# A change to a kernel

A Trainium2 kernel in raw Bass. Each change is traced through the code before it is run; then its result is given, and at the end why.

## The kernel

This version passes the check below.

~~~python
from contextlib import ExitStack
import numpy as np
import concourse.bass as bass
from concourse import mybir
F32 = mybir.dt.float32
F32R = mybir.dt.float32r
I32 = mybir.dt.int32
I16 = mybir.dt.int16
ALU = mybir.AluOpType
ACT = mybir.ActivationFunctionType
P = 128
BATCH, DIM, FIELDS = 512, 128, 26
TILES = BATCH // P
SLOTS = FIELDS + 1
HALF = (SLOTS - 1) // 2
ETS = SLOTS + 1
H1, H2 = 512, 256
ONEHOT = [2, 4, 6, 13, 14, 17, 18, 23, 24, 5, 8]
CHUNKS = [8, 8, 8, 8, 8, 8, 8, 8, 8, 10, 10]
NOH = len(ONEHOT)
CH_MAX = max(CHUNKS)
ROW_COLS = CH_MAX
GATHERED = [f for f in range(FIELDS) if f not in ONEHOT]
GROUP = [4, 4, 4, 3]
GROUPS = len(GROUP)
GROUP_AT = [sum(GROUP[:i]) for i in range(GROUPS + 1)]
DENSE_SLOT = 1
SET_SLOT = [0, 2, 4, 6, 8, 10]
GATHERED_SLOT = 12
assert GROUP_AT[-1] == len(GATHERED) and SLOTS % 2 == 1
RAWS = 3
SETS = [[0], [1, 2], [3, 4], [5, 6], [7, 8], [9, 10]]
SET_COUNT = len(SETS)
def unit_columns(u):
    n = [CHUNKS[j] for j in SETS[u // 2]]
    half, rest = min(n) // 2, (min(n) + max(n)) // 2
    cs = [*range(half), *range(min(n), rest)] if u % 2 == 0 else [*range(half, min(n)), *range(rest, max(n))]
    return [(c, s) for c in cs for s in range(len(n)) if c < n[s]]
UNITS = 2 * SET_COUNT
COLS = [unit_columns(u) for u in range(UNITS)]
COLS_MAX = max(len(q) for q in COLS)
MARKS = [[(c, [x for x, _ in q].index(c), [s for x, s in q if x == c][0], [x for x, _ in q].count(c))
          for c in sorted({x for x, _ in q})] for q in COLS]
TURN_BANKS = 3
PARTS = 8
ACT_MARKS = [1, 1, 0, 1, 1, 0, 1, 0, 1, 1, 1, 1]
ACT_AT = [3, 3, 3, 3, 3, 3, 3, 3, 3, 3, 4, 4]
def by_act(u, m):
    return ACT_AT[u] <= m < ACT_AT[u] + ACT_MARKS[u]
DVE_MARKS = [len(MARKS[u]) - ACT_MARKS[u] for u in range(UNITS)]
NEAR = SLOTS - HALF
ZCH = 3
ZF = SLOTS // ZCH
ZK = ZF * HALF
AHEAD = ZF + HALF
BLK = 32
QUADS = P // BLK
NT1, NT2 = H1 // P, H2 // P
def slot_fields():
    at = {DENSE_SLOT: 0}
    for slot, fields in zip(SET_SLOT, SETS):
        at.update({slot + s: 1 + ONEHOT[j] for s, j in enumerate(fields)})
    at.update({GATHERED_SLOT + k: 1 + f for k, f in enumerate(GATHERED)})
    return [at[slot] for slot in range(SLOTS)]
def w1_pair_rows():
    of = slot_fields()
    rows = []
    for f in range(SLOTS):
        for step in range(1, HALF + 1):
            a, b = sorted((of[f], of[(f + step) % SLOTS]))
            if a == 0:
                rows.append(DIM + b - 1)
            else:
                i, j = a - 1, b - 1
                rows.append(DIM + FIELDS + i * FIELDS - i * (i + 1) // 2 + j - i - 1)
    return rows
def dlrm_tower(nc, ids, ids_oh, dense_t, oh_tables, tables, w1_pairs, w1_dense, w2, w3, b1, b2, ident, rows, out):
    ctx = ExitStack()
    with ctx:
        def sb(name, shape, dt=F32):
            return ctx.enter_context(nc.sbuf_tensor(name, shape, dt))
        def psum(name, shape):
            return ctx.enter_context(nc.psum_tensor(name, shape, F32))
        def sem(name):
            return ctx.enter_context(nc.semaphore(name))
        ids_sb = sb("ids_sb", [P, TILES * FIELDS], I32)
        ids_bc = sb("ids_bc", [P, NOH, BATCH], I16)
        ident_sb = sb("ident_sb", [P, P])
        rows_sb = sb("rows_sb", [P, 2 * ROW_COLS + 1])
        raw = sb("raw", [P, RAWS, COLS_MAX * DIM])
        hi = sb("hi", [P, 2, COLS_MAX * DIM], F32R)
        lo = sb("lo", [P, 2, COLS_MAX * DIM], F32R)
        onehot = sb("onehot", [P, 2, COLS_MAX * BATCH], F32R)
        dist = sb("dist", [P, 2 * BATCH])
        vecs = sb("vecs", [P, BATCH, ETS])
        dense = sb("dense", [P, BATCH])
        got = sb("got", [P, TILES, len(GATHERED), DIM])
        zfull = sb("zfull", [P, SLOTS + HALF, BLK])
        pairs = sb("pairs", [P, SLOTS, HALF])
        zt = sb("zt", [ZK, ZCH, P])
        w1p_sb = sb("w1p_sb", [ZK, ZCH, H1])
        w1d_sb = sb("w1d_sb", [P, 2, H1])
        w2_sb = sb("w2_sb", [P, NT1, H2])
        w3_sb = sb("w3_sb", [P, NT2])
        b1_sb = sb("b1_sb", [P, NT1])
        b2_sb = sb("b2_sb", [P, NT2])
        h1 = sb("h1", [P, NT1, P])
        h2 = sb("h2", [P, NT2, BATCH])
        y_sb = sb("y_sb", [P, TILES])
        turn_ps = [psum(f"turn_ps{i}", [P, 512]) for i in range(TURN_BANKS)]
        gram_banks = psum("gram_ps", [P, 2, 512])
        gram_ps = gram_banks[:].rearrange("p s (b g) -> p (s b) g", g=BLK)
        zt_ps = psum("zt_ps", [P, 512])
        h1_banks = psum("h1_ps", [P, 2, 512])
        h1_ps = [h1_banks[:, i, :] for i in range(2)]
        set_banks = [gram_banks, h1_banks]
        h1_at = [h1_ps] * (TILES - 1) + [turn_ps[1:3]]
        h2_at = [[banks[m][:, 0:P] for m in range(NT2)] for banks in h1_at]
        y_ps = zt_ps[:, ZCH * P:ZCH * P + TILES]
        zt0_ps = turn_ps[0][0:ZK, 0:P]
        ids_in = sem("ids_in")
        rows_in = sem("rows_in")
        bc_in = [sem(f"bc_in{k}") for k in range(SET_COUNT)]
        table_in = [sem(f"table_in{u}") for u in range(UNITS)]
        table0_in = sem("table0_in")
        ident_in = sem("ident_in")
        dense_in = sem("dense_in")
        weights_in = sem("weights_in")
        dense_moved = sem("dense_moved")
        gathered = [[sem(f"gathered{t}_{i}") for i in range(GROUPS)] for t in range(TILES)]
        hi_ready = sem("hi_ready")
        lo_ready = sem("lo_ready")
        oh_dve = sem("oh_dve")
        dist_ready = sem("dist_ready")
        oh_act = sem("oh_act")
        looked_up = sem("looked_up")
        fixed_ready = sem("fixed_ready")
        turned = sem("turned")
        vecs_moved = sem("vecs_moved")
        gram_done = sem("gram_done")
        z_ready = sem("z_ready")
        near_ready = sem("near_ready")
        pairs_ready = sem("pairs_ready")
        zt_done = sem("zt_done")
        zt_ready = sem("zt_ready")
        zt0_ready = sem("zt0_ready")
        w1_summed = sem("w1_summed")
        h1_done = sem("h1_done")
        h1a_ready = sem("h1a_ready")
        h1b_ready = sem("h1b_ready")
        h2_done = sem("h2_done")
        h2_ready = sem("h2_ready")
        h2_far_ready = sem("h2_far_ready")
        y_done = sem("y_done")
        y_ready = sem("y_ready")
        out_done = sem("out_done")
        def walk(f0, f1):
            z = zfull[:]
            return bass.AP(z.tensor, z.offset + BLK + (BLK + 1) * f0, [z.ap[0], [BLK + 1, f1 - f0], [BLK, HALF]])
        def width(u):
            return len(COLS[u]) * DIM
        def dve_marks(u, m):
            return sum(DVE_MARKS[:u]) + sum(not by_act(u, i) for i in range(m))
        def act_marks(u, m):
            return sum(ACT_MARKS[:u]) + sum(by_act(u, i) for i in range(m))
        def mark_of(u, q):
            return [c for c, _, _, _ in MARKS[u]].index(COLS[u][q][0])
        def columns(u, m):
            c, q, s, n = MARKS[u][m]
            j = SETS[u // 2][s]
            there = onehot[:, u % 2, q * BATCH:(q + n) * BATCH].rearrange("p (n b) -> p n b", n=n)
            return there, ids_bc[:, j:j + n, :]
        block = ctx.enter_context(nc.Block())
        @block.sync
        def _(sp):
            half = width(0) // 2
            sp.dma_start(ids_bc[:, 0:len(SETS[0]), :], ids_oh[0:len(SETS[0])].rearrange("(o j) b -> o j b", o=1).to_broadcast(
                [P, len(SETS[0]), BATCH])).then_inc(bc_in[0], 16)
            sp.dma_start(raw[:, 0, 0:half], oh_tables[0][:, 0:half]).then_inc(table0_in, 16)
            sp.dma_start(raw[:, 0, half:width(0)], oh_tables[0][:, half:]).then_inc(table_in[0], 16)
            for u in range(1, UNITS):
                if u >= RAWS:
                    sp.wait_ge(lo_ready, u - RAWS + 1)
                sp.dma_start(raw[:, u % RAWS, 0:width(u)], oh_tables[u]).then_inc(table_in[u], 16)
                if u == 1:
                    sp.dma_start(ident_sb[:], ident).then_inc(ident_in, 16)
                if u % 2 == 1 and u < UNITS - 1:
                    k = u // 2 + 1
                    j, n = SETS[k][0], len(SETS[k])
                    sp.dma_start(ids_bc[:, j:j + n, :], ids_oh[j:j + n].rearrange("(o j) b -> o j b", o=1).to_broadcast(
                        [P, n, BATCH])).then_inc(bc_in[k], 16)
            sp.dma_start(dense[:], dense_t).then_inc(dense_in, 16)
            for there, here in ((w1p_sb, w1_pairs), (w1d_sb, w1_dense), (w2_sb, w2), (w3_sb, w3), (b1_sb, b1), (b2_sb, b2)):
                sp.dma_start(there[:], here).then_inc(weights_in, 16)
            sp.wait_ge(y_ready, 1)
            sp.dma_start(out, y_sb[:]).then_inc(out_done, 16)
            sp.wait_ge(out_done, 16)
        @block.gpsimd
        def _(pool):
            pool.wait_ge(ids_in, 16)
            for t in range(TILES):
                for i, k in ((i, k) for i in range(GROUPS) for k in range(GROUP_AT[i], GROUP_AT[i + 1])):
                    at = t * FIELDS + GATHERED[k]
                    nc.gpsimd.indirect_dma_start(
                        out=got[:, t, k, :], out_offset=None, in_=tables[k],
                        in_offset=bass.IndirectOffsetOnAxis(ap=ids_sb[:, at:at + 1], axis=0),
                    ).then_inc(gathered[t][i], 16)
        @block.scalar
        def _(act):
            half = width(0) // 2
            act.dma_start(rows_sb[:], rows).then_inc(rows_in, 16)
            act.dma_start(ids_sb[:], ids).then_inc(ids_in, 16)
            def split(u):
                if u >= 2:
                    act.wait_ge(looked_up, u - 1)
                if u == 0:
                    act.wait_ge(table0_in, 16)
                    nc.scalar.activation(hi[:, 0, 0:half], raw[:, 0, 0:half], ACT.Copy).then_inc(hi_ready, 1)
                    act.wait_ge(table_in[0], 16)
                    nc.scalar.activation(hi[:, 0, half:width(0)], raw[:, 0, half:width(0)], ACT.Copy).then_inc(hi_ready, 1)
                else:
                    act.wait_ge(table_in[u], 16)
                    nc.scalar.activation(hi[:, u % 2, 0:width(u)], raw[:, u % RAWS, 0:width(u)], ACT.Copy).then_inc(hi_ready, 1)
            def mark(u):
                act.wait_ge(rows_in, 16)
                act.wait_ge(bc_in[u // 2], 16)
                for m in range(ACT_AT[u], ACT_AT[u] + ACT_MARKS[u]):
                    c, _, _, fields = MARKS[u][m]
                    there, row_numbers = columns(u, m)
                    far = dist[:, 0:fields * BATCH].rearrange("p (n b) -> p n b", n=fields)
                    n = act_marks(u, m)
                    if n > 0:
                        act.wait_ge(oh_act, n)
                    nc.scalar.activation(far, row_numbers, ACT.Square, bias=rows_sb[:, ROW_COLS + c:ROW_COLS + c + 1]
                                         ).then_inc(dist_ready, 1)
                    act.wait_ge(dist_ready, n + 1)
                    nc.scalar.activation(there, far, ACT.Relu, bias=rows_sb[:, 2 * ROW_COLS:], scale=-1.0
                                         ).then_inc(oh_act, 1)
            def move_looked_up(k, b0=0, b1=BATCH):
                act.wait_ge(looked_up, 2 * k + 2)
                at, n = SET_SLOT[k], len(SETS[k])
                nc.scalar.activation(vecs[:, b0:b1, at:at + n], set_banks[k % 2][:, 0:n, b0:b1].rearrange("d s b -> d b s"),
                                     ACT.Copy).then_inc(fixed_ready, 1)
            def move_group(t, i):
                act.wait_ge(turned, GROUPS * t + i + 1)
                nc.scalar.activation(
                    vecs[:, t * P:(t + 1) * P, GATHERED_SLOT + GROUP_AT[i]:GATHERED_SLOT + GROUP_AT[i + 1]],
                    turn_ps[(GROUPS * t + i) % TURN_BANKS][:, 0:GROUP[i] * P].rearrange("d (s b) -> d b s", s=GROUP[i]),
                    ACT.Copy).then_inc(vecs_moved, 1)
            def relu_h1a(t):
                act.wait_ge(h1_done, 2 * t + 1)
                for n in range(NT1 // 2):
                    nc.scalar.activation(h1[:, n, :], h1_at[t][0][:, n * P:(n + 1) * P], ACT.Relu,
                                         bias=b1_sb[:, n:n + 1]).then_inc(h1a_ready, 1)
            def relu_h2(t):
                act.wait_ge(h2_done, NT2 * t + 1)
                nc.scalar.activation(h2[:, 0, t * P:(t + 1) * P], h2_at[t][0], ACT.Relu, bias=b2_sb[:, 0:1]).then_inc(h2_ready, 1)
            def near_pairs(t):
                act.wait_ge(z_ready, 2 * t + 1)
                if t > 0:
                    act.wait_ge(zt_done, t)
                nc.scalar.activation(pairs[:, 0:NEAR, :], walk(0, NEAR), ACT.Copy).then_inc(near_ready, 1)
            split(0)
            mark(0)
            split(1)
            mark(1)
            split(2)
            mark(2)
            move_looked_up(0)
            split(3)
            mark(3)
            move_group(0, 0)
            split(4)
            mark(4)
            move_looked_up(1)
            split(5)
            mark(5)
            move_group(0, 1)
            split(6)
            mark(6)
            move_looked_up(2)
            move_group(0, 2)
            split(7)
            mark(7)
            move_group(0, 3)
            split(8)
            mark(8)
            move_looked_up(3)
            split(9)
            mark(9)
            move_group(1, 0)
            split(10)
            mark(10)
            move_looked_up(4)
            move_group(1, 1)
            split(11)
            mark(11)
            move_group(1, 2)
            move_looked_up(5, 0, P)
            move_looked_up(5, P, BATCH)
            move_group(1, 3)
            act.wait_ge(weights_in, 6 * 16)
            move_group(2, 0)
            near_pairs(0)
            move_group(2, 1)
            relu_h1a(0)
            near_pairs(1)
            relu_h2(0)
            move_group(2, 2)
            move_group(2, 3)
            relu_h1a(1)
            move_group(3, 0)
            near_pairs(2)
            move_group(3, 1)
            relu_h2(1)
            move_group(3, 2)
            move_group(3, 3)
            relu_h1a(2)
            act.wait_ge(z_ready, 2 * (TILES - 1) + 1)
            act.wait_ge(zt_done, TILES - 1)
            nc.scalar.activation(pairs[:, 0:ZF, :], walk(0, ZF), ACT.Copy).then_inc(near_ready, 1)
            act.wait_ge(z_ready, 2 * (TILES - 1) + 2)
            nc.scalar.activation(pairs[:, ZF:NEAR, :], walk(ZF, NEAR), ACT.Copy).then_inc(near_ready, 1)
            act.wait_ge(zt_done, TILES)
            nc.scalar.activation(zt[:, 0, :], zt0_ps, ACT.Copy).then_inc(zt0_ready, 1)
            relu_h2(2)
            relu_h1a(TILES - 1)
            relu_h2(TILES - 1)
            act.wait_ge(y_done, 1)
            nc.scalar.activation(y_sb[:], y_ps, ACT.Copy).then_inc(y_ready, 1)
        @block.vector
        def _(dve):
            dve.wait_ge(rows_in, 16)
            for u in range(UNITS):
                if u % 2 == 0:
                    dve.wait_ge(bc_in[u // 2], 16)
                if u >= 2:
                    dve.wait_ge(looked_up, u - 1)
                for m, (c, _, _, _) in enumerate(MARKS[u]):
                    if by_act(u, m):
                        continue
                    there, row_numbers = columns(u, m)
                    nc.vector.tensor_scalar(there, row_numbers, rows_sb[:, c:c + 1], None, ALU.is_equal).then_inc(oh_dve, 1)
                dve.wait_ge(hi_ready, u + 2)
                nc.vector.tensor_tensor(lo[:, u % 2, 0:width(u)], raw[:, u % RAWS, 0:width(u)],
                                        hi[:, u % 2, 0:width(u)], ALU.subtract).then_inc(lo_ready, 1)
            dve.wait_ge(dense_in, 16)
            nc.vector.tensor_copy(vecs[:, :, DENSE_SLOT], dense[:]).then_inc(dense_moved, 1)
            dve.wait_ge(weights_in, 6 * 16)
            nc.vector.tensor_tensor(w1d_sb[:, 0, :], w1d_sb[:, 0, :], w1d_sb[:, 1, :], ALU.add).then_inc(w1_summed, 1)
            def pair_products(t):
                dve.wait_ge(gram_done, t + 1)
                if t > 0:
                    dve.wait_ge(near_ready, t)
                    dve.wait_ge(pairs_ready, t)
                nc.vector.transpose(zfull[:, 0:SLOTS, :], gram_ps[:, :, 0:SLOTS].rearrange("q b g -> q g b")
                                    ).then_inc(z_ready, 1)
                nc.vector.transpose(zfull[:, SLOTS:, :], gram_ps[:, :, 0:HALF].rearrange("q b g -> q g b")
                                    ).then_inc(z_ready, 1)
                dve.wait_ge(z_ready, 2 * t + 2)
                if t > 0:
                    dve.wait_ge(zt_done, t)
                nc.vector.tensor_copy(pairs[:, NEAR:, :], walk(NEAR, SLOTS)).then_inc(pairs_ready, 1)
            def zt_copy(t):
                dve.wait_ge(zt_done, t + 1)
                if t > 0:
                    dve.wait_ge(h1_done, 2 * t)
                nc.vector.tensor_copy(zt[:].rearrange("k c b -> k (c b)"), zt_ps[0:ZK, 0:ZCH * P]
                                      ).then_inc(zt_ready, 1)
            def relu_h1b(t):
                dve.wait_ge(h1_done, 2 * t + 2)
                if t > 0:
                    dve.wait_ge(h2_done, NT2 * t)
                for n in range(NT1 // 2, NT1):
                    m = n - NT1 // 2
                    nc.vector.tensor_scalar(h1[:, n, :], h1_at[t][1][:, m * P:(m + 1) * P], b1_sb[:, n:n + 1], 0.0,
                                            ALU.add, ALU.max).then_inc(h1b_ready, 1)
            def relu_h2_far(t):
                dve.wait_ge(h2_done, NT2 * t + 2)
                nc.vector.tensor_scalar(h2[:, 1, t * P:(t + 1) * P], h2_at[t][1], b2_sb[:, 1:2], 0.0, ALU.add, ALU.max
                                        ).then_inc(h2_far_ready, 1)
            pair_products(0)
            zt_copy(0)
            relu_h1b(0)
            pair_products(1)
            relu_h2_far(0)
            zt_copy(1)
            relu_h1b(1)
            pair_products(2)
            relu_h2_far(1)
            zt_copy(2)
            relu_h1b(2)
            dve.wait_ge(gram_done, TILES)
            dve.wait_ge(near_ready, TILES - 1)
            dve.wait_ge(pairs_ready, TILES - 1)
            for row, g0, g1 in ((0, 0, AHEAD), (AHEAD, AHEAD, SLOTS), (SLOTS, 0, HALF)):
                nc.vector.transpose(zfull[:, row:row + g1 - g0, :], gram_ps[:, :, g0:g1].rearrange("q b g -> q g b")
                                    ).then_inc(z_ready, 1)
            dve.wait_ge(z_ready, 2 * (TILES - 1) + 3)
            dve.wait_ge(zt_done, TILES - 1)
            nc.vector.tensor_copy(pairs[:, NEAR:, :], walk(NEAR, SLOTS)).then_inc(pairs_ready, 1)
            dve.wait_ge(zt_done, TILES + 1)
            dve.wait_ge(h1_done, 2 * (TILES - 1))
            nc.vector.tensor_copy(zt[:, 1:, :].rearrange("k c b -> k (c b)"), zt_ps[0:ZK, P:ZCH * P]).then_inc(zt_ready, 1)
            relu_h2_far(2)
            relu_h1b(TILES - 1)
            relu_h2_far(TILES - 1)
        @block.tensor
        def _(pe):
            def look_up(u):
                banks = set_banks[u // 2 % 2]
                if u >= 4 and u % 2 == 0:
                    pe.wait_ge(fixed_ready, u // 2 - 1)
                for q, (c, s) in enumerate(COLS[u]):
                    m = mark_of(u, q)
                    if by_act(u, m):
                        pe.wait_ge(oh_act, act_marks(u, m) + 1)
                    else:
                        pe.wait_ge(oh_dve, dve_marks(u, m) + 1)
                    if q == 0:
                        pe.wait_ge(hi_ready, u + 2 if u > 0 else 1)
                    if u == 0 and q == len(COLS[0]) // 2:
                        pe.wait_ge(hi_ready, 2)
                    nc.tensor.matmul(banks[:, s, :], hi[:, u % 2, q * DIM:(q + 1) * DIM],
                                     onehot[:, u % 2, q * BATCH:(q + 1) * BATCH], start=(c == 0), stop=False)
                pe.wait_ge(lo_ready, u + 1)
                for q, (c, s) in enumerate(COLS[u]):
                    last = nc.tensor.matmul(banks[:, s, :], lo[:, u % 2, q * DIM:(q + 1) * DIM],
                                            onehot[:, u % 2, q * BATCH:(q + 1) * BATCH], start=False,
                                            stop=(c == CHUNKS[SETS[u // 2][s]] - 1))
                last.then_inc(looked_up, 1)
            def turn_group(t, i):
                n = GROUPS * t + i
                pe.wait_ge(gathered[t][i], 16 * GROUP[i])
                if n >= TURN_BANKS:
                    pe.wait_ge(vecs_moved, n + 1 - TURN_BANKS)
                for k in range(GROUP[i]):
                    last = nc.tensor.transpose(turn_ps[n % TURN_BANKS][:, k * P:(k + 1) * P], got[:, t, GROUP_AT[i] + k, :],
                                               ident_sb[:])
                last.then_inc(turned, 1)
            def gram(t, part=0, parts=1):
                if part == 0:
                    pe.wait_ge(vecs_moved, GROUPS * t + GROUPS)
                    if t > 0:
                        pe.wait_ge(z_ready, 2 * t)
                for b in range(BLK * part // parts, BLK * (part + 1) // parts):
                    for j in range(QUADS):
                        v = vecs[:, t * P + BLK * j + b, 0:SLOTS]
                        last = nc.tensor.matmul(gram_ps[BLK * j:BLK * j + SLOTS, b, 0:SLOTS], v, v,
                                                start=True, stop=True)
                if part == parts - 1:
                    last.then_inc(gram_done, 1)
            def turn_pairs(t, c0=0):
                pe.wait_ge(near_ready, t + 1 if c0 == 0 else t + 2)
                for c in range(c0, ZCH):
                    if ZF * (c + 1) > NEAR >= ZF * c:
                        pe.wait_ge(pairs_ready, t + 1)
                    last = nc.tensor.transpose(zt_ps[0:ZK, c * P:(c + 1) * P],
                                               pairs[:, ZF * c:ZF * (c + 1), :].rearrange("b f s -> b (f s)"),
                                               ident_sb[:])
                last.then_inc(zt_done, 1)
            def layer1_dense(t, parts=range(NT1)):
                for n in parts:
                    bank, col = h1_at[t][n // 2], (n % 2) * P
                    nc.tensor.matmul(bank[:, col:col + P], w1d_sb[:, 0, n * P:(n + 1) * P], dense[:, t * P:(t + 1) * P],
                                     start=(n % 2 == 0), stop=False, skip_group_check=True)
            def layer1_pairs(t, parts=range(NT1), c0=0):
                pe.wait_ge(zt_ready, t + 1)
                for n in parts:
                    bank, col = h1_at[t][n // 2], (n % 2) * P
                    for c in range(c0, ZCH):
                        last = nc.tensor.matmul(bank[:, col:col + P], w1p_sb[:, c, n * P:(n + 1) * P], zt[:, c, :],
                                                start=False, stop=(c == ZCH - 1), skip_group_check=True)
                    if n % 2 == 1:
                        last.then_inc(h1_done, 1)
            def layer2(t):
                for m in range(NT2):
                    for n in range(NT1):
                        if m == 0 and n == 0:
                            pe.wait_ge(h1a_ready, NT1 // 2 * (t + 1))
                        if m == 0 and n >= NT1 // 2:
                            pe.wait_ge(h1b_ready, NT1 // 2 * t + n - NT1 // 2 + 1)
                        last = nc.tensor.matmul(h2_at[t][m], w2_sb[:, n, m * P:(m + 1) * P],
                                                h1[:, n, :], start=(n == 0), stop=(n == NT1 - 1))
                    last.then_inc(h2_done, 1)
            def layer3(t):
                for m in range(NT2):
                    pe.wait_ge(h2_far_ready if m else h2_ready, t + 1)
                    last = nc.tensor.matmul(y_ps[:, t:t + 1], h2[:, m, t * P:(t + 1) * P], w3_sb[:, m:m + 1],
                                            start=(m == 0), stop=(m == NT2 - 1))
                if t == TILES - 1:
                    last.then_inc(y_done, 1)
            look_up(0)
            look_up(1)
            look_up(2)
            pe.wait_ge(ident_in, 16)
            turn_group(0, 0)
            look_up(3)
            look_up(4)
            turn_group(0, 1)
            look_up(5)
            turn_group(0, 2)
            look_up(6)
            turn_group(0, 3)
            look_up(7)
            look_up(8)
            turn_group(1, 0)
            look_up(9)
            turn_group(1, 1)
            look_up(10)
            turn_group(1, 2)
            look_up(11)
            turn_group(1, 3)
            pe.wait_ge(fixed_ready, SET_COUNT)
            pe.wait_ge(dense_moved, 1)
            gram(0, 0, PARTS)
            pe.wait_ge(weights_in, 6 * 16)
            pe.wait_ge(w1_summed, 1)
            gram(0, 1, PARTS)
            pe.wait_ge(fixed_ready, SET_COUNT + 1)
            layer1_dense(0, [0])
            gram(0, 2, PARTS)
            gram(0, 3, PARTS)
            layer1_dense(0, [1])
            gram(0, 4, PARTS)
            gram(0, 5, PARTS)
            layer1_dense(0, [2])
            gram(0, 6, PARTS)
            layer1_dense(0, [3])
            gram(0, 7, PARTS)
            turn_group(2, 0)
            turn_group(2, 1)
            gram(1, 0, PARTS)
            gram(1, 1, PARTS)
            turn_pairs(0)
            gram(1, 2, PARTS)
            gram(1, 3, PARTS)
            layer1_pairs(0, [0])
            gram(1, 4, PARTS)
            layer1_pairs(0, [1])
            gram(1, 5, PARTS)
            layer1_pairs(0, [2])
            gram(1, 6, PARTS)
            layer1_pairs(0, [3])
            gram(1, 7, PARTS)
            layer2(0)
            turn_group(2, 2)
            turn_pairs(1)
            turn_group(2, 3)
            gram(2, 0, PARTS)
            gram(2, 1, PARTS)
            pe.wait_ge(h2_ready, 1)
            pe.wait_ge(h2_far_ready, 1)
            layer1_dense(1, [0])
            gram(2, 2, PARTS)
            layer1_dense(1, [1])
            gram(2, 3, PARTS)
            layer1_dense(1, [2])
            gram(2, 4, PARTS)
            layer1_dense(1, [3])
            gram(2, 5, PARTS)
            layer1_pairs(1, [0])
            gram(2, 6, PARTS)
            layer1_pairs(1, [1])
            gram(2, 7, PARTS)
            layer1_pairs(1, [2, 3])
            turn_group(3, 0)
            layer2(1)
            turn_group(3, 1)
            turn_pairs(2)
            pe.wait_ge(h2_ready, 2)
            pe.wait_ge(h2_far_ready, 2)
            layer1_dense(2)
            turn_group(3, 2)
            layer1_pairs(2)
            turn_group(3, 3)
            layer3(0)
            layer3(1)
            gram(3, 0, PARTS)
            gram(3, 1, PARTS)
            layer1_dense(3, [0])
            gram(3, 2, PARTS)
            gram(3, 3, PARTS)
            layer1_dense(3, [1])
            gram(3, 4, PARTS)
            gram(3, 5, PARTS)
            layer1_dense(3, [2])
            gram(3, 6, PARTS)
            layer1_dense(3, [3])
            gram(3, 7, PARTS)
            layer2(2)
            pe.wait_ge(near_ready, TILES)
            nc.tensor.transpose(zt0_ps, pairs[:, 0:ZF, :].rearrange("b f s -> b (f s)"), ident_sb[:]).then_inc(zt_done, 1)
            turn_pairs(TILES - 1, 1)
            pe.wait_ge(zt0_ready, 1)
            for n in range(NT1):
                bank, col = h1_at[TILES - 1][n // 2], (n % 2) * P
                nc.tensor.matmul(bank[:, col:col + P], w1p_sb[:, 0, n * P:(n + 1) * P], zt[:, 0, :],
                                 start=False, stop=False, skip_group_check=True)
            layer1_pairs(TILES - 1, c0=1)
            layer3(2)
            layer2(TILES - 1)
            layer3(TILES - 1)
def kernel(**inputs):
    import concourse.bacc as bacc
    from concourse.bass_utils import run_bass_kernel_spmd
    a = {k: np.asarray(v) for k, v in inputs.items()}
    ids = a["ids"]
    w1 = a["W_top1"]
    row_of = (np.arange(P)[:, None] + P * np.arange(CH_MAX)[None, :]).astype(np.float32)
    rows = np.concatenate([row_of, -row_of, np.ones((P, 1), np.float32)], axis=1)
    arrays = {
        "ids": ids.reshape(P, TILES * FIELDS),
        "ids_oh": np.concatenate([ids[:, f].reshape(P, TILES).T.reshape(BATCH) for f in ONEHOT]).reshape(NOH, BATCH).astype(np.int16),
        "dense_t": a["r_dense_features"].reshape(P, TILES, DIM).transpose(2, 1, 0).reshape(DIM, BATCH),
        "w1_pairs": w1[w1_pair_rows()].reshape(ZCH, ZK, H1).transpose(1, 0, 2),
        "w1_dense": np.stack([w1[:DIM], w1[-DIM:]], axis=1),
        "w2": a["W_top2"].reshape(NT1, P, H2).transpose(1, 0, 2),
        "w3": a["W_top3"].reshape(NT2, P).T,
        "b1": a["b_top1"].reshape(NT1, P).T,
        "b2": a["b_top2"].reshape(NT2, P).T,
        "ident": np.eye(P, dtype=np.float32),
        "rows": rows,
    }
    padded = [np.concatenate([a[f"tbl_{f}"], np.zeros((n * P - len(a[f"tbl_{f}"]), DIM), np.float32)])
              for f, n in zip(ONEHOT, CHUNKS)]
    for u in range(UNITS):
        arrays[f"oh_{u}"] = np.concatenate([padded[SETS[u // 2][s]][c * P:(c + 1) * P] for c, s in COLS[u]], axis=1)
    for f in GATHERED:
        arrays[f"tbl_{f}"] = a[f"tbl_{f}"]
    arrays = {k: np.ascontiguousarray(v) for k, v in arrays.items()}
    nc = bacc.Bacc("TRN2", target_bir_lowering=False, num_devices=1)
    d = {k: nc.dram_tensor(k, v.shape, mybir.dt.from_np(v.dtype), kind="ExternalInput").ap()
         for k, v in arrays.items()}
    y = nc.dram_tensor("y", (BATCH, 1), F32, kind="ExternalOutput").ap()
    dlrm_tower(nc, d["ids"], d["ids_oh"], d["dense_t"], [d[f"oh_{u}"] for u in range(UNITS)],
               [d[f"tbl_{f}"] for f in GATHERED], d["w1_pairs"], d["w1_dense"], d["w2"], d["w3"],
               d["b1"], d["b2"], d["ident"], d["rows"], y.rearrange("(p t) o -> p (t o)", t=TILES))
    r = run_bass_kernel_spmd(nc, [arrays], core_ids=[0])
    return r.results[0]["y"]
~~~

## The check

Each version is built for the chip and then run in the instruction-level simulator with its race detector on. The run must end, and the outputs must be finite and agree with the reference within bounds. A version can fail by a data race, a semaphore race, a deadlock, NaN or inf, wrong values, a read of memory that it has not written, or a refusal by the build. The simulator fills memory that was never written with NaN and refuses most reads of bytes that still belong to an earlier tile. The race detector takes semaphore waits and drains, with what follows from them, as order. Queue order serves between TensorE's matmuls and transposes, except in the row-tile case below; on another engine it does not order a compute instruction's write after an earlier compute instruction's read, whatever the distance. It also counts as data races, when nothing orders them, two engines on one PSUM bank and 32-partition quadrant, reads included; two matmuls from different row tiles of one tiling mode into one bank and quadrant; and two Pool instructions in which different Q7 cores both read or both write the same 16 partitions, the cores being counted from each operand's start partition. A wait on an engine's compute instruction covers its earlier compute instructions. Most reads of SBUF or PSUM bytes last written under another tensor's name are refused, padding included.

## Change 1, to the kernel above

~~~diff
--- before.py
+++ after.py
@@ -15,21 +15,21 @@
 HALF = (SLOTS - 1) // 2
 ETS = SLOTS + 1
 H1, H2 = 512, 256
-ONEHOT = [2, 4, 6, 13, 14, 17, 18, 23, 24, 5, 8]
-CHUNKS = [8, 8, 8, 8, 8, 8, 8, 8, 8, 10, 10]
+ONEHOT = [2, 4, 6, 13, 14, 17, 18, 23, 24, 5, 8, 9]
+CHUNKS = [8, 8, 8, 8, 8, 8, 8, 8, 8, 10, 10, 10]
 NOH = len(ONEHOT)
 CH_MAX = max(CHUNKS)
 ROW_COLS = CH_MAX
 GATHERED = [f for f in range(FIELDS) if f not in ONEHOT]
-GROUP = [4, 4, 4, 3]
+GROUP = [4, 4, 3, 3]
 GROUPS = len(GROUP)
 GROUP_AT = [sum(GROUP[:i]) for i in range(GROUPS + 1)]
-DENSE_SLOT = 1
+DENSE_SLOT = 23
 SET_SLOT = [0, 2, 4, 6, 8, 10]
-GATHERED_SLOT = 12
+GROUP_SLOT = [12, 16, 20, 24]
 assert GROUP_AT[-1] == len(GATHERED) and SLOTS % 2 == 1
 RAWS = 3
-SETS = [[0], [1, 2], [3, 4], [5, 6], [7, 8], [9, 10]]
+SETS = [[0, 1], [2, 3], [4, 5], [6, 7], [8, 9], [10, 11]]
 SET_COUNT = len(SETS)
 def unit_columns(u):
     n = [CHUNKS[j] for j in SETS[u // 2]]
@@ -42,8 +42,9 @@
 MARKS = [[(c, [x for x, _ in q].index(c), [s for x, s in q if x == c][0], [x for x, _ in q].count(c))
           for c in sorted({x for x, _ in q})] for q in COLS]
 TURN_BANKS = 3
+PAUSES = (39, 41, 51)
 PARTS = 8
-ACT_MARKS = [1, 1, 0, 1, 1, 0, 1, 0, 1, 1, 1, 1]
+ACT_MARKS = [0, 1, 1, 1, 1, 0, 1, 1, 1, 1, 1, 1]
 ACT_AT = [3, 3, 3, 3, 3, 3, 3, 3, 3, 3, 4, 4]
 def by_act(u, m):
     return ACT_AT[u] <= m < ACT_AT[u] + ACT_MARKS[u]
@@ -60,7 +61,7 @@
     at = {DENSE_SLOT: 0}
     for slot, fields in zip(SET_SLOT, SETS):
         at.update({slot + s: 1 + ONEHOT[j] for s, j in enumerate(fields)})
-    at.update({GATHERED_SLOT + k: 1 + f for k, f in enumerate(GATHERED)})
+    at.update({GROUP_SLOT[i] + k: 1 + GATHERED[GROUP_AT[i] + k] for i in range(GROUPS) for k in range(GROUP[i])})
     return [at[slot] for slot in range(SLOTS)]
 def w1_pair_rows():
     of = slot_fields()
@@ -104,8 +105,8 @@
         w3_sb = sb("w3_sb", [P, NT2])
         b1_sb = sb("b1_sb", [P, NT1])
         b2_sb = sb("b2_sb", [P, NT2])
-        h1 = sb("h1", [P, NT1, P])
-        h2 = sb("h2", [P, NT2, BATCH])
+        h1 = sb("h1", [P, 2, NT1, P])
+        h2 = dist[:].rearrange("p (m b) -> p m b", m=NT2)
         y_sb = sb("y_sb", [P, TILES])
         turn_ps = [psum(f"turn_ps{i}", [P, 512]) for i in range(TURN_BANKS)]
         gram_banks = psum("gram_ps", [P, 2, 512])
@@ -114,8 +115,10 @@
         h1_banks = psum("h1_ps", [P, 2, 512])
         h1_ps = [h1_banks[:, i, :] for i in range(2)]
         set_banks = [gram_banks, h1_banks]
-        h1_at = [h1_ps] * (TILES - 1) + [turn_ps[1:3]]
-        h2_at = [[banks[m][:, 0:P] for m in range(NT2)] for banks in h1_at]
+        h1_at = [[h1_ps[t % 2][:, n * P:(n + 1) * P] for n in range(NT1)] for t in range(TILES - 1)]
+        h2_at = [[h1_ps[t % 2][:, m * P:(m + 1) * P] for m in range(NT2)] for t in range(TILES - 1)]
+        h1_at.append([turn_ps[1 + n // 2][:, n % 2 * P:(n % 2 + 1) * P] for n in range(NT1)])
+        h2_at.append([turn_ps[1 + m][:, 0:P] for m in range(NT2)])
         y_ps = zt_ps[:, ZCH * P:ZCH * P + TILES]
         zt0_ps = turn_ps[0][0:ZK, 0:P]
         ids_in = sem("ids_in")
@@ -174,6 +177,7 @@
         @block.sync
         def _(sp):
             half = width(0) // 2
+            sp.dma_start(ids_sb[:], ids).then_inc(ids_in, 16)
             sp.dma_start(ids_bc[:, 0:len(SETS[0]), :], ids_oh[0:len(SETS[0])].rearrange("(o j) b -> o j b", o=1).to_broadcast(
                 [P, len(SETS[0]), BATCH])).then_inc(bc_in[0], 16)
             sp.dma_start(raw[:, 0, 0:half], oh_tables[0][:, 0:half]).then_inc(table0_in, 16)
@@ -201,6 +205,8 @@
             for t in range(TILES):
                 for i, k in ((i, k) for i in range(GROUPS) for k in range(GROUP_AT[i], GROUP_AT[i + 1])):
                     at = t * FIELDS + GATHERED[k]
+                    if t * len(GATHERED) + k in PAUSES:
+                        pool.wait_ge(gram_done, PAUSES.index(t * len(GATHERED) + k) + 1)
                     nc.gpsimd.indirect_dma_start(
                         out=got[:, t, k, :], out_offset=None, in_=tables[k],
                         in_offset=bass.IndirectOffsetOnAxis(ap=ids_sb[:, at:at + 1], axis=0),
@@ -209,7 +215,6 @@
         def _(act):
             half = width(0) // 2
             act.dma_start(rows_sb[:], rows).then_inc(rows_in, 16)
-            act.dma_start(ids_sb[:], ids).then_inc(ids_in, 16)
             def split(u):
                 if u >= 2:
                     act.wait_ge(looked_up, u - 1)
@@ -244,17 +249,18 @@
             def move_group(t, i):
                 act.wait_ge(turned, GROUPS * t + i + 1)
                 nc.scalar.activation(
-                    vecs[:, t * P:(t + 1) * P, GATHERED_SLOT + GROUP_AT[i]:GATHERED_SLOT + GROUP_AT[i + 1]],
+                    vecs[:, t * P:(t + 1) * P, GROUP_SLOT[i]:GROUP_SLOT[i] + GROUP[i]],
                     turn_ps[(GROUPS * t + i) % TURN_BANKS][:, 0:GROUP[i] * P].rearrange("d (s b) -> d b s", s=GROUP[i]),
                     ACT.Copy).then_inc(vecs_moved, 1)
             def relu_h1a(t):
                 act.wait_ge(h1_done, 2 * t + 1)
                 for n in range(NT1 // 2):
-                    nc.scalar.activation(h1[:, n, :], h1_at[t][0][:, n * P:(n + 1) * P], ACT.Relu,
-                                         bias=b1_sb[:, n:n + 1]).then_inc(h1a_ready, 1)
-            def relu_h2(t):
-                act.wait_ge(h2_done, NT2 * t + 1)
-                nc.scalar.activation(h2[:, 0, t * P:(t + 1) * P], h2_at[t][0], ACT.Relu, bias=b2_sb[:, 0:1]).then_inc(h2_ready, 1)
+                    nc.scalar.activation(h1[:, t % 2, n, :], h1_at[t][n], ACT.Relu, bias=b1_sb[:, n:n + 1]).then_inc(h1a_ready, 1)
+            def relu_h2(t, ms=range(NT2)):
+                act.wait_ge(h2_done, NT2 * t + ms[-1] + 1)
+                for m in ms:
+                    nc.scalar.activation(h2[:, m, t * P:(t + 1) * P], h2_at[t][m], ACT.Relu, bias=b2_sb[:, m:m + 1]
+                                         ).then_inc(h2_ready, 1)
             def near_pairs(t):
                 act.wait_ge(z_ready, 2 * t + 1)
                 if t > 0:
@@ -267,55 +273,52 @@
             split(2)
             mark(2)
             move_looked_up(0)
+            move_group(0, 0)
             split(3)
             mark(3)
-            move_group(0, 0)
             split(4)
             mark(4)
             move_looked_up(1)
+            move_group(0, 1)
             split(5)
             mark(5)
-            move_group(0, 1)
+            move_group(0, 2)
             split(6)
             mark(6)
             move_looked_up(2)
-            move_group(0, 2)
+            move_group(0, 3)
             split(7)
             mark(7)
-            move_group(0, 3)
             split(8)
             mark(8)
             move_looked_up(3)
+            move_group(1, 0)
             split(9)
             mark(9)
-            move_group(1, 0)
+            move_group(1, 1)
             split(10)
             mark(10)
             move_looked_up(4)
-            move_group(1, 1)
+            move_group(1, 2)
             split(11)
             mark(11)
-            move_group(1, 2)
             move_looked_up(5, 0, P)
             move_looked_up(5, P, BATCH)
             move_group(1, 3)
             act.wait_ge(weights_in, 6 * 16)
             move_group(2, 0)
             near_pairs(0)
+            near_pairs(1)
             move_group(2, 1)
-            relu_h1a(0)
-            near_pairs(1)
             relu_h2(0)
             move_group(2, 2)
             move_group(2, 3)
-            relu_h1a(1)
+            relu_h2(1)
             move_group(3, 0)
             near_pairs(2)
             move_group(3, 1)
-            relu_h2(1)
             move_group(3, 2)
             move_group(3, 3)
-            relu_h1a(2)
             act.wait_ge(z_ready, 2 * (TILES - 1) + 1)
             act.wait_ge(zt_done, TILES - 1)
             nc.scalar.activation(pairs[:, 0:ZF, :], walk(0, ZF), ACT.Copy).then_inc(near_ready, 1)
@@ -325,7 +328,7 @@
             nc.scalar.activation(zt[:, 0, :], zt0_ps, ACT.Copy).then_inc(zt0_ready, 1)
             relu_h2(2)
             relu_h1a(TILES - 1)
-            relu_h2(TILES - 1)
+            relu_h2(TILES - 1, [0])
             act.wait_ge(y_done, 1)
             nc.scalar.activation(y_sb[:], y_ps, ACT.Copy).then_inc(y_ready, 1)
         @block.vector
@@ -367,27 +370,22 @@
                     dve.wait_ge(h1_done, 2 * t)
                 nc.vector.tensor_copy(zt[:].rearrange("k c b -> k (c b)"), zt_ps[0:ZK, 0:ZCH * P]
                                       ).then_inc(zt_ready, 1)
-            def relu_h1b(t):
+            def relu_h1b(t, ns=range(NT1)):
                 dve.wait_ge(h1_done, 2 * t + 2)
-                if t > 0:
-                    dve.wait_ge(h2_done, NT2 * t)
-                for n in range(NT1 // 2, NT1):
-                    m = n - NT1 // 2
-                    nc.vector.tensor_scalar(h1[:, n, :], h1_at[t][1][:, m * P:(m + 1) * P], b1_sb[:, n:n + 1], 0.0,
-                                            ALU.add, ALU.max).then_inc(h1b_ready, 1)
+                for n in ns:
+                    nc.vector.tensor_scalar(h1[:, t % 2, n, :], h1_at[t][n], b1_sb[:, n:n + 1], 0.0, ALU.add, ALU.max
+                                            ).then_inc(h1b_ready, 1)
             def relu_h2_far(t):
                 dve.wait_ge(h2_done, NT2 * t + 2)
                 nc.vector.tensor_scalar(h2[:, 1, t * P:(t + 1) * P], h2_at[t][1], b2_sb[:, 1:2], 0.0, ALU.add, ALU.max
                                         ).then_inc(h2_far_ready, 1)
             pair_products(0)
             zt_copy(0)
+            pair_products(1)
             relu_h1b(0)
-            pair_products(1)
-            relu_h2_far(0)
             zt_copy(1)
             relu_h1b(1)
             pair_products(2)
-            relu_h2_far(1)
             zt_copy(2)
             relu_h1b(2)
             dve.wait_ge(gram_done, TILES)
@@ -402,8 +400,7 @@
             dve.wait_ge(zt_done, TILES + 1)
             dve.wait_ge(h1_done, 2 * (TILES - 1))
             nc.vector.tensor_copy(zt[:, 1:, :].rearrange("k c b -> k (c b)"), zt_ps[0:ZK, P:ZCH * P]).then_inc(zt_ready, 1)
-            relu_h2_far(2)
-            relu_h1b(TILES - 1)
+            relu_h1b(TILES - 1, range(NT1 // 2, NT1))
             relu_h2_far(TILES - 1)
         @block.tensor
         def _(pe):
@@ -459,56 +456,64 @@
                                                pairs[:, ZF * c:ZF * (c + 1), :].rearrange("b f s -> b (f s)"),
                                                ident_sb[:])
                 last.then_inc(zt_done, 1)
+            def first_of_bank(t, n):
+                return n == 0 or (t == TILES - 1 and n == NT1 // 2)
             def layer1_dense(t, parts=range(NT1)):
                 for n in parts:
-                    bank, col = h1_at[t][n // 2], (n % 2) * P
-                    nc.tensor.matmul(bank[:, col:col + P], w1d_sb[:, 0, n * P:(n + 1) * P], dense[:, t * P:(t + 1) * P],
-                                     start=(n % 2 == 0), stop=False, skip_group_check=True)
+                    nc.tensor.matmul(h1_at[t][n], w1d_sb[:, 0, n * P:(n + 1) * P], dense[:, t * P:(t + 1) * P],
+                                     start=first_of_bank(t, n), stop=False, skip_group_check=True)
             def layer1_pairs(t, parts=range(NT1), c0=0):
                 pe.wait_ge(zt_ready, t + 1)
                 for n in parts:
-                    bank, col = h1_at[t][n // 2], (n % 2) * P
                     for c in range(c0, ZCH):
-                        last = nc.tensor.matmul(bank[:, col:col + P], w1p_sb[:, c, n * P:(n + 1) * P], zt[:, c, :],
+                        last = nc.tensor.matmul(h1_at[t][n], w1p_sb[:, c, n * P:(n + 1) * P], zt[:, c, :],
                                                 start=False, stop=(c == ZCH - 1), skip_group_check=True)
                     if n % 2 == 1:
                         last.then_inc(h1_done, 1)
             def layer2(t):
+                one_bank = t < TILES - 1
                 for m in range(NT2):
                     for n in range(NT1):
                         if m == 0 and n == 0:
-                            pe.wait_ge(h1a_ready, NT1 // 2 * (t + 1))
-                        if m == 0 and n >= NT1 // 2:
-                            pe.wait_ge(h1b_ready, NT1 // 2 * t + n - NT1 // 2 + 1)
-                        last = nc.tensor.matmul(h2_at[t][m], w2_sb[:, n, m * P:(m + 1) * P],
-                                                h1[:, n, :], start=(n == 0), stop=(n == NT1 - 1))
+                            if one_bank:
+                                pe.wait_ge(h1b_ready, NT1 * (t + 1))
+                            else:
+                                pe.wait_ge(h1a_ready, NT1 // 2)
+                        if m == 0 and n >= NT1 // 2 and not one_bank:
+                            pe.wait_ge(h1b_ready, NT1 * t + n - NT1 // 2 + 1)
+                        last = nc.tensor.matmul(h2_at[t][m], w2_sb[:, n, m * P:(m + 1) * P], h1[:, t % 2, n, :],
+                                                start=(n == 0 and not (one_bank and m > 0)), stop=(n == NT1 - 1),
+                                                skip_group_check=True)
                     last.then_inc(h2_done, 1)
             def layer3(t):
                 for m in range(NT2):
-                    pe.wait_ge(h2_far_ready if m else h2_ready, t + 1)
+                    if t == TILES - 1 and m == NT2 - 1:
+                        pe.wait_ge(h2_far_ready, 1)
+                    else:
+                        pe.wait_ge(h2_ready, NT2 * t + m + 1)
                     last = nc.tensor.matmul(y_ps[:, t:t + 1], h2[:, m, t * P:(t + 1) * P], w3_sb[:, m:m + 1],
                                             start=(m == 0), stop=(m == NT2 - 1))
                 if t == TILES - 1:
                     last.then_inc(y_done, 1)
             look_up(0)
             look_up(1)
-            look_up(2)
             pe.wait_ge(ident_in, 16)
             turn_group(0, 0)
+            look_up(2)
             look_up(3)
+            turn_group(0, 1)
             look_up(4)
-            turn_group(0, 1)
+            turn_group(0, 2)
             look_up(5)
-            turn_group(0, 2)
+            turn_group(0, 3)
             look_up(6)
-            turn_group(0, 3)
             look_up(7)
+            turn_group(1, 0)
             look_up(8)
-            turn_group(1, 0)
+            turn_group(1, 1)
             look_up(9)
-            turn_group(1, 1)
+            turn_group(1, 2)
             look_up(10)
-            turn_group(1, 2)
             look_up(11)
             turn_group(1, 3)
             pe.wait_ge(fixed_ready, SET_COUNT)
@@ -529,64 +534,59 @@
             layer1_dense(0, [3])
             gram(0, 7, PARTS)
             turn_group(2, 0)
-            turn_group(2, 1)
+            layer1_dense(1, [0, 1])
             gram(1, 0, PARTS)
             gram(1, 1, PARTS)
-            turn_pairs(0)
+            layer1_dense(1, [2])
             gram(1, 2, PARTS)
             gram(1, 3, PARTS)
-            layer1_pairs(0, [0])
+            turn_pairs(0)
             gram(1, 4, PARTS)
-            layer1_pairs(0, [1])
             gram(1, 5, PARTS)
-            layer1_pairs(0, [2])
+            layer1_dense(1, [3])
             gram(1, 6, PARTS)
-            layer1_pairs(0, [3])
             gram(1, 7, PARTS)
+            layer1_pairs(0)
+            turn_pairs(1)
+            turn_group(2, 1)
+            layer1_pairs(1)
             layer2(0)
             turn_group(2, 2)
-            turn_pairs(1)
             turn_group(2, 3)
+            layer2(1)
+            pe.wait_ge(h2_ready, NT2)
             gram(2, 0, PARTS)
             gram(2, 1, PARTS)
-            pe.wait_ge(h2_ready, 1)
-            pe.wait_ge(h2_far_ready, 1)
-            layer1_dense(1, [0])
+            layer1_dense(2, [0])
             gram(2, 2, PARTS)
-            layer1_dense(1, [1])
             gram(2, 3, PARTS)
-            layer1_dense(1, [2])
+            layer1_dense(2, [1])
             gram(2, 4, PARTS)
-            layer1_dense(1, [3])
             gram(2, 5, PARTS)
-            layer1_pairs(1, [0])
+            layer1_dense(2, [2])
             gram(2, 6, PARTS)
-            layer1_pairs(1, [1])
+            layer1_dense(2, [3])
             gram(2, 7, PARTS)
-            layer1_pairs(1, [2, 3])
             turn_group(3, 0)
-            layer2(1)
-            turn_group(3, 1)
-            turn_pairs(2)
-            pe.wait_ge(h2_ready, 2)
-            pe.wait_ge(h2_far_ready, 2)
-            layer1_dense(2)
-            turn_group(3, 2)
-            layer1_pairs(2)
-            turn_group(3, 3)
             layer3(0)
             layer3(1)
+            turn_pairs(2)
+            turn_group(3, 1)
+            layer1_pairs(2)
+            turn_group(3, 2)
+            turn_group(3, 3)
+            pe.wait_ge(vecs_moved, GROUPS * (TILES - 1) + 2)
+            layer1_dense(3, [0])
             gram(3, 0, PARTS)
             gram(3, 1, PARTS)
-            layer1_dense(3, [0])
+            layer1_dense(3, [1])
             gram(3, 2, PARTS)
             gram(3, 3, PARTS)
-            layer1_dense(3, [1])
+            layer1_dense(3, [2])
             gram(3, 4, PARTS)
             gram(3, 5, PARTS)
-            layer1_dense(3, [2])
+            layer1_dense(3, [3])
             gram(3, 6, PARTS)
-            layer1_dense(3, [3])
             gram(3, 7, PARTS)
             layer2(2)
             pe.wait_ge(near_ready, TILES)
@@ -594,8 +594,7 @@
             turn_pairs(TILES - 1, 1)
             pe.wait_ge(zt0_ready, 1)
             for n in range(NT1):
-                bank, col = h1_at[TILES - 1][n // 2], (n % 2) * P
-                nc.tensor.matmul(bank[:, col:col + P], w1p_sb[:, 0, n * P:(n + 1) * P], zt[:, 0, :],
+                nc.tensor.matmul(h1_at[TILES - 1][n], w1p_sb[:, 0, n * P:(n + 1) * P], zt[:, 0, :],
                                  start=False, stop=False, skip_group_check=True)
             layer1_pairs(TILES - 1, c0=1)
             layer3(2)
~~~

### Trace

1. Hunks in order.
- `ONEHOT`/`CHUNKS` gain field 9 (10 chunks). `GROUP` is `[4,4,3,3]`, `DENSE_SLOT` 23, `GROUP_SLOT` is new, `SETS` are six pairs.
- `PAUSES`, `ACT_MARKS`, `slot_fields`.
- `h1` gains a `t % 2` axis; `h2` becomes a view of `dist`.
- `h1_at`/`h2_at`: tiles 0–2 in the single bank `h1_ps[t % 2]`, tile 3 in `turn_ps[1]`, `turn_ps[2]`.
- The `ids` DMA moves to SP; Pool gains `gram_done` waits.
- ACT: `move_group`, `relu_h1a`, `relu_h2`, new order.
- DVE: `relu_h1b` takes all four `n`, drops its `h2_done` wait; `relu_h2_far` only for tile 3.
- PE: `start` flags, waits of `layer2`/`layer3`, new order.

2. Indices. `GATHERED` has 14 fields, `GROUP_AT = [0,4,8,11,14]`. Slots: sets 0–11, groups 12–15, 16–19, 20–22, dense 23, group 3 at 24–26. All 27 are written once, by disjoint elements, and `slot_fields` uses the same map. Units 0–7: 8 columns, 4 marks, ACT mark 3 where present. Units 8, 9 (`n=[8,10]`): chunks 0–3, 8 and 4–7, 9, giving 9 columns; chunk 8 has `s=1`, so `j=9`. Units 10, 11: 10 columns, mark 4. Unit 0's `half` is 4 columns, matching `q == len(COLS[0]) // 2`. The row count of `tbl_9` is left out, so its fit in 1280 rows cannot be tested.

3. Space. `COLS_MAX` stays 10. Per partition: `ids_bc` +1024, `got` −2048, `h1` +2048, `h2` −4096. Net −3072 bytes.

4. `ids_in` still has one DMA, and Pool still opens with `wait_ge(ids_in, 16)`.

5. Do the pauses close a cycle? Index 39 is t=2, k=11; 41 is t=2, k=13; both feed `gathered[2][3]`, needing `gram_done` 1 and 2. Index 51 is t=3, k=9, in `gathered[3][2]`, needing 3. `gram(1, 7)` precedes `turn_group(2, 3)` and `gram(2, 7)` precedes `turn_group(3, 2)`. `gram(1)`, behind `turn_group(2, 0)`, needs indices up to 31; `gram(2)` needs indices up to 41. No cycle.

6. Lookup phase, PE against ACT.
- `look_up(3)` needs `split(3)`, behind `move_group(0, 0)` (`turned` 1); `turn_group(0, 0)` precedes `look_up(2)`.
- `look_up(5)`, `(6)`, `(7)` need `turned` 2, 3, 4; each turn is issued earlier.
- `look_up(9)`, `(10)`, `(11)` need `turned` 5, 6, 7; likewise earlier.
- `turn_group` n=3..7 needs `vecs_moved` 1..5, each given by a move that depends only on earlier PE work.
- `mark(0)` is empty; `mark(1)` has n=0 and gives `oh_act` 1, which is `act_marks(1, 3) + 1`.

7. Is `dist` still being read when `h2` is written? The last read is the Relu of `mark(11)`. PE waits for its `oh_act` value in `look_up(11)`, and `relu_h2(0)` waits for `h2_done` 2, a later PE instruction. `relu_h2_far(3)` follows `h2_done` 8. The tensor name is `dist` throughout, fp32 SBUF, shape `[P, 2, 512]`. `layer3(t)` reads blocks (0,t), (1,t): ACT writes both for t=0–2, ACT and DVE one each for t=3.

8. Flags. The Trainium skill, PSUM — Partial Sum Buffer, states that a starting matmul clears the written bits of the whole bank on its quadrants, and that a later one overwrites where the bit is clear. `layer1_dense(t, [0])` starts; n=1–3 land on columns 128–511 with clear bits and overwrite; `layer1_pairs` adds. No other start hits `h1_ps[t % 2]` between. Tile 3 starts at n=0 (`turn_ps[1]`) and n=2 (`turn_ps[2]`), after the last turns into those banks. `layer2` one-bank: m=0, n=0 clears; m=1, n=0 overwrites columns 128–255. The page warns that groups must use disjoint columns; they do.

9. Tiles 0 and 1. `fixed_ready` 7 frees both `h1_banks` before `layer1_dense(0)` and `(1)`.
- `gram(1, 0)`: `vecs_moved` 8, `z_ready` 2.
- `turn_pairs(0)`: `near_ready` 1, behind `move_group(2, 0)` (`turned` 9, issued).
- `layer1_pairs(0)`: `zt_ready` 1, gives `h1_done` 2.
- `turn_pairs(1)`: `near_pairs(1)` needs `z_ready` 3 from `pair_products(1)`, needing `gram_done` 2, already issued. It rewrites `zt_ps` after `zt_ready` 1.
- `layer1_pairs(1)`: `zt_copy(1)` waits `zt_done` 2, `h1_done` 2. Gives `h1_done` 4.
- `layer2(0)` waits `h1b_ready` 4, all four DVE reads of `h1_ps[0]`; `layer2(1)` waits 8.
- ACT reads `h1_ps[0]` only after `h2_done` 2, when both groups are complete, and `h1_ps[1]` after 4.

10. Tile 2. `pe.wait_ge(h2_ready, NT2)` frees `h1_ps[0]` before `layer1_dense(2, [0])`. `gram(2, 0)` needs `vecs_moved` 12 (`turned` 12 issued) and `z_ready` 4. With the `h2_done` wait gone, can `relu_h1b(2)` overwrite `h1[:, 0]` under `layer2(0)`? It waits `h1_done` 6, incremented by a matmul after `layer2(0)`; the same PSUM page states that matmuls complete in program order. `layer2(2)` waits `h1b_ready` 12.

11. The `zt_ps` bank also holds `y_ps`. `layer3(0)`, `(1)` write it after `zt_ready` 2 was waited; `zt_copy(2)` reads after `zt_done` 3, from `turn_pairs(2)`, later on PE. Their waits are `h2_ready` 1–4; `relu_h2(1)` needs `h2_done` 4, issued. `turn_pairs(2)` needs `near_ready` 3, behind `move_group(3, 0)` (`turned` 13, issued). `layer3(2)` follows `zt_ready` 4. Later starts clear bits, not the finished `y` columns 384–386.

12. Tile 3. n=13 uses bank 1, n=14 bank 2, n=15 bank 0.
- `layer1_dense(3, [0])` writes bank 1 after `vecs_moved` 14, the move of n=13.
- `layer1_dense(3, [2])` writes bank 2 after `gram(3, 0)` waited 16; so does `zt0_ps` in bank 0.
- `relu_h1a(3)` waits `h1_done` 7 and reads bank 1 while PE writes bank 2; it writes `h1[:, 1]`, last read by `layer2(1)`, earlier on PE.
- `h1a_ready` now totals 2, equal to `NT1 // 2`. `h1b_ready` 13, 14 come from `relu_h1b(3)`, so m=1 writes bank 2 after both DVE reads.
- `relu_h2(3, [0])` waits `h2_done` 7 and gives `h2_ready` 7; `h2_far_ready` totals 1. `layer3(3)` waits exactly these.
- `layer3(2)` waits 5, 6 from `relu_h2(2)`, behind the `zt0_ready` copy (`zt_done` 4, issued).

13. Semaphores. `h2_ready` and `h1a_ready` come from ACT alone, `h1b_ready` from DVE alone, `gram_done` from PE alone. Each `gathered[t][i]` is waited at its full `16 * GROUP[i]`. The new DVE reads have one PSUM input and start at partition 0.

14. No fault was found in order, flags, counts or space. The riskiest new access is `layer1_dense(3, [0])` into `turn_ps[1]`, closed by `pe.wait_ge(vecs_moved, GROUPS * (TILES - 1) + 2)`; next is the reuse of `dist`, closed through `look_up(11)`. The size of `tbl_9` stays untested. The version is expected to pass.

Verdict before the run: it passes the check (chance of passing: 88 in 100).

### Result

The version passed the check.

## Why change 1 passed

A near version failed with a data race:

~~~text
PsumBankConflict: PSUM bank conflict (core 0): Activation READ(h1_ps) and the earlier PE WRITE(h1_ps) both use PSUM bank 6, partitions 0-31, and nothing orders them: the earlier instruction is PE instruction #515 and engine Activation is only synchronized with PE instructions through #509.
Prior Instruction I-1276 :  PE Matmult out=[dt.float32@h1_ps_set+384:[[1024, 128], [1, 128]]] in=[dt.float32@zt_set+256:[[384, 117], [1, 128]], dt.float32@w1p_sb_set+1408:[[1536, 117], [1, 128]]] start_tensor_calc=False stop_tensor_calc=True tile_size=(128, 128) tile_position=(0, 0)  update:S[h1_done]++1
[cut]
~~~

From that version to this one (the hunks that bear on the fault; 5 others are left out):

~~~diff
--- before.py
+++ after.py
@@ -256,9 +256,10 @@
                 act.wait_ge(h1_done, 2 * t + 1)
                 for n in range(NT1 // 2):
-                    nc.scalar.activation(h1[:, t % 2, n, :], h1_at[t][n], ACT.Relu,
-                                         bias=b1_sb[:, n:n + 1]).then_inc(h1a_ready, 1)
-            def relu_h2(t):
-                act.wait_ge(h2_done, NT2 * t + 1)
-                nc.scalar.activation(h2[:, 0, t * P:(t + 1) * P], h2_at[t][0], ACT.Relu, bias=b2_sb[:, 0:1]).then_inc(h2_ready, 1)
+                    nc.scalar.activation(h1[:, t % 2, n, :], h1_at[t][n], ACT.Relu, bias=b1_sb[:, n:n + 1]).then_inc(h1a_ready, 1)
+            def relu_h2(t, ms=range(NT2)):
+                act.wait_ge(h2_done, NT2 * t + ms[-1] + 1)
+                for m in ms:
+                    nc.scalar.activation(h2[:, m, t * P:(t + 1) * P], h2_at[t][m], ACT.Relu, bias=b2_sb[:, m:m + 1]
+                                         ).then_inc(h2_ready, 1)
             def near_pairs(t):
                 act.wait_ge(z_ready, 2 * t + 1)
@@ -309,7 +310,5 @@
             near_pairs(0)
             near_pairs(1)
-            relu_h1a(0)
             move_group(2, 1)
-            relu_h1a(1)
             relu_h2(0)
             move_group(2, 2)
@@ -319,5 +318,4 @@
             near_pairs(2)
             move_group(3, 1)
-            relu_h1a(2)
             move_group(3, 2)
             move_group(3, 3)
@@ -373,9 +371,9 @@
                 nc.vector.tensor_copy(zt[:].rearrange("k c b -> k (c b)"), zt_ps[0:ZK, 0:ZCH * P]
                                       ).then_inc(zt_ready, 1)
-            def relu_h1b(t):
+            def relu_h1b(t, ns=range(NT1)):
                 dve.wait_ge(h1_done, 2 * t + 2)
-                for n in range(NT1 // 2, NT1):
-                    nc.vector.tensor_scalar(h1[:, t % 2, n, :], h1_at[t][n], b1_sb[:, n:n + 1], 0.0,
-                                            ALU.add, ALU.max).then_inc(h1b_ready, 1)
+                for n in ns:
+                    nc.vector.tensor_scalar(h1[:, t % 2, n, :], h1_at[t][n], b1_sb[:, n:n + 1], 0.0, ALU.add, ALU.max
+                                            ).then_inc(h1b_ready, 1)
             def relu_h2_far(t):
                 dve.wait_ge(h2_done, NT2 * t + 2)
@@ -481,9 +476,10 @@
                     for n in range(NT1):
                         if m == 0 and n == 0:
-                            pe.wait_ge(h1a_ready, NT1 // 2 * (t + 1))
                             if one_bank:
-                                pe.wait_ge(h1b_ready, NT1 // 2 * (t + 1))
+                                pe.wait_ge(h1b_ready, NT1 * (t + 1))
+                            else:
+                                pe.wait_ge(h1a_ready, NT1 // 2)
                         if m == 0 and n >= NT1 // 2 and not one_bank:
-                            pe.wait_ge(h1b_ready, NT1 // 2 * t + n - NT1 // 2 + 1)
+                            pe.wait_ge(h1b_ready, NT1 * t + n - NT1 // 2 + 1)
                         last = nc.tensor.matmul(h2_at[t][m], w2_sb[:, n, m * P:(m + 1) * P], h1[:, t % 2, n, :],
                                                 start=(n == 0 and not (one_bank and m > 0)), stop=(n == NT1 - 1),
~~~

The weak place is `h1_at`: tiles 0–2 now keep all four `n` blocks in one bank, `h1_ps[t % 2]`. The Trainium skill, PSUM — Partial Sum Buffer, states that two engines on one bank and quadrant collide even at disjoint columns; the message applies the same rule.

The near version still ran `relu_h1a(0)`, `(1)`, `(2)` behind `act.wait_ge(h1_done, 2 * t + 1)`, which covers n=0 and 1 alone. The named write is `h1_ps_set+384` from `w1p_sb_set+1408` (2·512 + 384), so c=2, n=3 of `layer1_pairs`. It is #515 and ACT is synchronized through #509: six matmuls, n=2 and 3 times three chunks. The read is cut off; it is likely `relu_h1a(0)`.

The original kernel has the same wait. There n=2 and 3 went to `h1_at[t][1]`, another bank.

In this version `relu_h1b` reads all four blocks behind `dve.wait_ge(h1_done, 2 * t + 2)`, after the bank's last layer-1 matmul. `layer2` rewrites the bank after `h1b_ready` reaches `NT1 * (t + 1)`. `relu_h2` waits for `NT2 * t + ms[-1] + 1`, which is 2 for tile 0, so both groups are complete. `relu_h1a` remains for tile 3, whose halves lie in `turn_ps[1]` and `turn_ps[2]`. Behaviour on the chip: not run.

The trace in hindsight. Step 9 decided it: `h1b_ready` 4 and 8 before `layer2`, and ACT's layer-phase reads of `h1_ps` behind `h2_done` 2 and 4; step 12 kept `relu_h1a(3)` on a bank that PE had left. Step 9 did not quote the `2 * t + 2` wait of `relu_h1b` for tiles 0 and 1; step 10 gave it for tile 2 (6). Step 14 ranked `turn_ps[1]` first, while the near version broke on the shared `h1_ps` bank. Steps 2 and 14 left the size of `tbl_9` open as unprinted; the pass shows that it fits 1280 rows.

To carry over. When blocks that lay in two PSUM banks are packed into one, check for each reader that its wait covers the last matmul issued into that bank before the read, not just the matmuls of its own columns. Check also that no second engine reads the bank unordered.
